# A change to a kernel

A Trainium2 kernel in raw Bass. Each change is traced through the code before it is run; then its result is given, and at the end why.

## The kernel

This version passes the check below. Parts that the changes do not touch are left out, as marked.

~~~python
import math
from contextlib import ExitStack
import numpy as np
import concourse.bass as bass
from concourse import mybir
F32 = mybir.dt.float32
F32R = mybir.dt.float32r
BF16 = mybir.dt.bfloat16
I32 = mybir.dt.int32
U8 = mybir.dt.uint8
ALU = mybir.AluOpType
ACT = mybir.ActivationFunctionType
AX = mybir.AxisListType
P = 128
D = 512
DC = D // P
HEADS = 16
HD = D // HEADS
# ... lines 19 to 21 left out
EXPERTS = 16
RANK = 32
TOK = 512
TJ = TOK // P
LN_EPS = 1e-5
GS_EPS = 1e-8
# ... lines 28 to 34 stand in the diff
SIN_MAX = 3.1415925
class Parts:
    pass
def after(eng, sem, n):
    if not isinstance(n, int) or n > 0:
        eng.wait_ge(sem, n)
def shape_constants():
    half = D // 2
    freqs = np.exp(np.arange(half, dtype=np.float32) * np.float32(-math.log(10000.0) / (half - 1)))
    out = np.zeros((P, C_COLS), np.float32)
# ... lines 45 to 51 stand in the diff
def rounds(eng, last, batch_of, first_full, last_full, emit):
    n = 0
    while n <= last:
        end = n
        while first_full <= n and end + 1 <= last_full and batch_of(end + 1) == batch_of(n):
            end += 1
        if end > n:
            with eng.Fori(n, end + 1) as i:
# ... lines 60 to 63 left out
class Chain:
    def __init__(self, eng, sem, base):
        self.eng, self.sem, self.base, self.n = eng, sem, base, 0
    def __call__(self, ins):
        self.n += 1
        ins.then_inc(self.sem, 1)
        self.eng.wait_ge(self.sem, self.base + self.n)
def setup_stage(nc, net, em):
    B = net.B
    with ExitStack() as ctx:
        def sb(name, shape, dt=F32):
            return ctx.enter_context(nc.sbuf_tensor(name, shape, dt))
        def sem(name):
            return ctx.enter_context(nc.semaphore(name))
        consts = net.consts
# ... lines 79 to 111 left out
        def _(sp):
            sp.dma_start(consts[:], net.given["shape_consts"]).then_inc(s_small, 16)
            sp.dma_start(ints[:, 0, :], rows(net.given["t_step"])).then_inc(s_small, 16)
            sp.dma_start(ints[:, 1, :], rows(net.given["domain"])).then_inc(s_small, 16)
# ... lines 116 to 124 left out
        def _(act):
# ... lines 126 to 130 left out
        def _(dve):
# ... lines 132 to 134 left out
            ident = consts[:, C_IDENT:C_IDENT + P]
# ... lines 136 to 180 left out
            for b in range(B):
# ... lines 182 to 188 left out
                for e in range(EXPERTS):
                    to = net.exp_w[:, b, :] if e == EXPERTS - 1 else wacc[:]
                    link(v.scalar_tensor_tensor(to, experts[:, e, :], hotv[:, b, e:e + 1], wacc[:], ALU.mult, ALU.add))
            for n in range(2 * B):
                b, k = divmod(n, 2)
                dve.wait_ge(s_ada, n + 1)
                to = net.ada_scale[:, b, :] if k == 0 else net.ada_shift[:, b, :]
# ... lines 196 to 201 left out
        def _(pe):
# ... lines 203 to 211 left out
def embed_weights(nc, ctx):
    def sb(name, shape, dt=F32):
        return ctx.enter_context(nc.sbuf_tensor(name, shape, dt))
# ... lines 215 to 225 left out
    em.bv = sb("em_bv", [P, D])
    em.x_in = sb("em_x_in", [P, TJ, D])
    em.gs = [sb(f"em_gs{i}", [P, 2, DC, RANK + 1]) for i in range(2)]
    em.s_x = ctx.enter_context(nc.semaphore("em_x_in_done"))
    em.s_w = ctx.enter_context(nc.semaphore("em_weights_in"))
    em.n_w = 14
    return em
def load_embed_weights(sp, net, em):
    xv = net.given["x"].rearrange("b (t j p) d -> (b t) p j d", j=TJ, p=P)
    sp.dma_start(em.x_in[:], xv[0]).then_inc(em.s_x, 16)
    sp.dma_start(em.down[:], net.given["down_WT"].rearrange("(c p) a -> p c a", p=P)).then_inc(em.s_w, 16)
    sp.dma_start(em.down_b[:], net.given["down_b"].rearrange("(p a) -> p a", a=1)).then_inc(em.s_w, 16)
    sp.dma_start(em.up[:], net.given["up_WT"]).then_inc(em.s_w, 16)
    for to, v in ((em.up_b, net.given["up_b"]), (em.gamma, net.given["ln_gamma"]), (em.beta, net.given["ln_beta"]), (em.bv, net.given["bv"])):
        sp.dma_start(to[:], rows(v)).then_inc(em.s_w, 16)
    for m, w in enumerate((net.given["U"], net.given["V"])):
        sp.dma_start(em.gs[0][:, m, :, 0:RANK], w.rearrange("(c p) r -> p c r", p=P)).then_inc(em.s_w, 16)
    for to, w in ((em.wq, net.given["Wq"]), (em.wk, net.given["Wk"]), (em.wv, net.given["Wv"])):
        sp.dma_start(to[:], w.rearrange("(c p) n -> p c n", p=P)).then_inc(em.s_w, 16)
    for k, v in enumerate((net.given["bq"], net.given["bk"])):
        sp.dma_start(em.bqk[:, k, :], v).then_inc(em.s_w, 16)
def embed_stage(nc, net, em):
    B, S = net.B, net.S
    NB = S // TOK
    NT = B * NB
    with ExitStack() as ctx:
        def sb(name, shape, dt=F32):
            return ctx.enter_context(nc.sbuf_tensor(name, shape, dt))
        def sem(name):
            return ctx.enter_context(nc.semaphore(name))
# ... lines 256 to 258 left out
        down_b, bqk, up_b, gamma, beta, bv = em.down_b, em.bqk, em.up_b, em.gamma, em.beta, em.bv
# ... lines 260 to 262 left out
        hid = sb("em_hid", [P, TOK])
        hid2 = sb("em_hid2", [P, TOK])
        res = sb("em_res", [P, TJ, D])
        x1_t = sb("em_x1_t", [P, DC, TOK])
# ... lines 267 to 273 stand in the diff
        rstd = sb("em_rstd", [P, TJ])
        gs_row = sb("em_gs_columns", [P, 2, DC, P])
        gs_norm = sb("em_gs_norms", [P, 4])
        half_of = sb("em_half", [P, 2])
# ... lines 278 to 286 left out
        ps_t = [ctx.enter_context(nc.psum_tensor(f"em_ps_t{i}", [P, 512], F32)) for i in range(4)]
        ps_m = [ctx.enter_context(nc.psum_tensor(f"em_ps_m{i}", [P, 512], F32)) for i in range(4)]
# ... lines 289 to 294 left out
        s_exp = sem("em_expert_done")
# ... lines 296 to 302 left out
        s_v_out = sem("em_v_ready")
# ... lines 304 to 312 left out
        s_qk_st = [sem(f"em_{a}_stored") for a in "qk"]
        s_v_st = sem("em_v_stored")
# ... lines 315 to 326 left out
        def drive(eng, emit):
            rounds(eng, NT, batch_of, 2, NT - 2, emit)
        block = ctx.enter_context(nc.Block())
        @block.sync
# ... lines 331 to 337 stand in the diff
                    sp.wait_ge(s_xup, n + 1)
                    sp.wait_ge(s_xt, 4 * n + 4)
                    sp.dma_start(x_in[:], xv[n + 1]).then_inc(s_x, 16)
                if n0 >= 1:
                    sp.wait_ge(s_x0, 8 * p + 8)
                    sp.dma_start(x1v[p], res[:]).then_inc(s_x1_st, 16)
                    for k, (hi, lo) in enumerate(((net.q_hi, net.q_lo), (net.k_hi, net.k_lo))):
                        sp.wait_ge(s_split, 8 * p + 4 * k + 4)
                        for to, frm in ((hi, qk_hi), (lo, qk_lo)):
# ... lines 347 to 353 stand in the diff
            sp.wait_ge(s_qk_st[1], 32 * NT)
            sp.wait_ge(s_v_st, 16 * NT)
        @block.tensor
        def _(pe):
            ident = net.consts[:, C_IDENT:C_IDENT + P]
            pe.wait_ge(s_w, 16 * n_w)
            def emit(n, n0, b):
# ... lines 361 to 371 left out
                if n0 >= 1:
                    for c in range(DC):
                        pe.wait_ge(s_x0, 8 * p + 8)
                        pe.wait_ge(s_xt_out, 4 * p + c + 1)
                        for j in range(TJ):
                            last = pe.transpose(ps_t[c][:, j * P:(j + 1) * P], res[:, j, c * P:(c + 1) * P], ident)
                        last.then_inc(s_x1t, 1)
                if n0 < NT:
# ... lines 380 to 386 left out
                    if n0 >= 2:
                        pe.wait_ge(s_v_out, 4 * (n - 2) + 4)
# ... lines 389 to 393 left out
                    pe.matmul(ps_m[1][:], net.exp_w[:, b, :], hid[:], start=True, stop=True).then_inc(s_exp, 1)
                    pe.wait_ge(s_hid2, n + 1)
                    for j in range(TJ):
                        pe.matmul(ps_m[j][:], hid2[:, j * P:(j + 1) * P], up[:], start=True, stop=True).then_inc(s_up, 1)
# ... lines 398 to 447 left out
        def _(act):
            act.wait_ge(s_w, 16 * n_w)
            def emit(n, n0, b):
# ... lines 451 to 467 left out
                if n0 >= 1:
                    for k in range(2):
                        for c in range(DC):
# ... lines 471 to 474 left out
                            act.activation(qk32[:, g % 2, :], ps_m[c][:], ACT.Identity,
                                           bias=bqk[:, k, c:c + 1]).then_inc(s_qk32, 1)
            drive(act, emit)
        @block.gpsimd
        def _(pool):
# ... lines 480 to 520 left out
        def _(dve):
# ... lines 522 to 529 left out
            def emit(n, n0, b):
                p = n - 1
                link = Chain(dve, s_link, n * 2 * (TJ + 1))
                def gs_turn(turn):
                    if n0 < 1:
                        return
                    for k in range(turn * per_turn, (turn + 1) * per_turn):
                        i = p * per_round + k
                        src, to = gs[k % 2], gs[(k + 1) % 2]
# ... lines 539 to 554 left out
                def splits(g0):
                    if n0 < 1:
                        return
                    for g in (g0, g0 + 1):
# ... lines 559 to 565 left out
                        v.scalar_tensor_tensor(qk_lo[:, k, c, :], frm, factor, qk_hi[:, k, c, :].bitcast(F32),
                                               ALU.mult, ALU.subtract).then_inc(s_split, 1)
# ... lines 568 to 577 left out
                def scaled(half):
                    factor = gamma[:] if half == 0 else net.ada_scale[:, b, :]
                    dve.wait_ge(s_rs, 2 * n + half + 1)
                    for j in range(TJ):
                        link(v.tensor_scalar(res[:, j, :], res[:, j, :], mv[:, j, 0:1], rstd[:, j:j + 1],
                                             ALU.subtract, ALU.mult))
                        v.tensor_tensor(res[:, j, :], res[:, j, :], factor, ALU.mult).then_inc(s_n1, 1)
                if n0 < NT:
                    dve.wait_ge(s_exp, n + 1)
                    if n0 >= 1:
                        dve.wait_ge(s_up, 4 * n)
                    v.tensor_scalar(hid2[:], ps_m[1][:], net.exp_bias[:, b:b + 1], None, ALU.add).then_inc(s_hid2, 1)
                    dve.wait_ge(s_xup, n + 1)
                    for j in range(TJ):
# ... lines 592 to 595 left out
                        v.tensor_tensor(res[:, j, :], ps_m[j][:], x_up[:, j, :], ALU.add).then_inc(s_res, 1)
# ... lines 597 to 610 left out
                splits(6)
                gs_turn(3)
                if n0 >= 1:
                    for j in range(TJ):
# ... lines 615 to 621 stand in the diff
                    (net.basis[:].rearrange("p c r -> p (c r)"), ps_t[0][:, 0:DC * RANK])]
            for n, (to, frm) in enumerate(ends):
                dve.wait_ge(s_end, n + 1)
                v.tensor_copy(to, frm).then_inc(s_end_out, 1)
# ... lines 626 to 979 stand in the diff
    NT = B * NB
    with ExitStack() as ctx:
        def sb(name, shape, dt=F32):
            return ctx.enter_context(nc.sbuf_tensor(name, shape, dt))
        def sem(name):
            return ctx.enter_context(nc.semaphore(name))
# ... lines 986 to 1011 left out
        ps_m = [ctx.enter_context(nc.psum_tensor(f"ff_ps_m{i}", [P, 512], F32)) for i in range(4)]
# ... lines 1013 to 1051 left out
        def _(sp):
            cxv = net.ctx.rearrange("(t j p) d -> t p j d", j=TJ, p=P)
# ... lines 1054 to 1064 left out
            def emit(n, n0, b):
                if n0 >= 2:
                    sp.wait_ge(s_f_out, n - 1)
                    sp.dma_start(fv[n - 2], feats[:]).then_inc(s_f_st, 16)
                if n0 < NT - 1:
                    sp.wait_ge(s_ct, 4 * n + 4)
                    sp.dma_start(cx[:], cxv[n + 1]).then_inc(s_cx, 16)
                    sp.wait_ge(s_res, 4 * n + 4)
                    sp.dma_start(x1[:], x1v[n + 1]).then_inc(s_x1, 16)
                if n0 >= 1 and n0 <= NT:
                    sp.wait_ge(s_x3, 4 * n)
                    sp.dma_start(x3v[n - 1], x3[:]).then_inc(s_x3_st, 16)
# ... lines 1077 to 1080 left out
        def _(pe):
            ident = net.consts[:, C_IDENT:C_IDENT + P]
# ... lines 1083 to 1167 left out
        def _(act):
# ... lines 1169 to 1213 left out
            def emit(n, n0, b):
                front, middle, tail = n0 < NT, 1 <= n0 <= NT, n0 >= 2
                if middle:
                    if n0 >= 2:
                        pool.wait_ge(s_x3, 4 * (n - 1))
                    pool.tensor_tensor(x2[:], res[:], b2[:].unsqueeze(1).broadcast_to([P, TJ, D]),
                                       ALU.add).then_inc(s_x2, 1)
                if front:
                    link = Chain(pool, s_plink, 3 + n)
                    pool.wait_ge(s_x1, 16 * (n + 1))
                    pool.tensor_tensor(x1[:], x1[:], bo[:].unsqueeze(1).broadcast_to([P, TJ, D]),
                                       ALU.add).then_inc(s_x1b, 1)
                    pool.wait_ge(s_mv, n + 1)
                    link(pool.tensor_tensor(rstd[:], mv[:, :, 1], eps[:], ALU.add))
                    pool.tensor_tensor(rstd[:], rstd[:], minus_half[:], ALU.pow).then_inc(s_rs, 1)
                    for j in range(TJ):
                        pool.wait_ge(s_n, 4 * n + j + 1)
                        pool.tensor_tensor(hn[:, j, :], hn[:, j, :], beta2[:], ALU.add).then_inc(s_hn, 1)
                if middle:
                    for j in range(TJ):
                        pool.wait_ge(s_x3, 4 * (n - 1) + j + 1)
                        pool.tensor_tensor(net.sums[:, b, :], net.sums[:, b, :], x3[:, j, :], ALU.add).then_inc(s_acc, 1)
                        pool.wait_ge(s_acc, 4 * (n - 1) + j + 1)
# ... lines 1237 to 1285 left out
def output_stage(nc, net):
    B, S = net.B, net.S
    NB = S // TOK
    GH = D // 4
# ... lines 1290 to 1292 left out
    with ExitStack() as ctx:
        def sb(name, shape, dt=F32):
            return ctx.enter_context(nc.sbuf_tensor(name, shape, dt))
        def sem(name):
            return ctx.enter_context(nc.semaphore(name))
# ... lines 1298 to 1318 left out
        s_pool = sem("ou_pooled_done")
# ... lines 1320 to 1332 left out
        def _(sp):
# ... lines 1334 to 1348 left out
            def store(m, more):
                for i in range(BUFS):
                    sp.wait_ge(s_y, (BUFS * m + i) * TJ + TJ + C_Y)
                    sp.dma_start(ov[BUFS * m + i], x3[i][:]).then_inc(s_out[i], 16)
                if more:
                    for i in range(BUFS):
                        sp.wait_ge(s_out[i], 16 * m + 16)
                        load(BUFS * (m + 1) + i, i)
# ... lines 1357 to 1364 left out
        def _(pe):
# ... lines 1366 to 1371 left out
            last.then_inc(s_pool, 1)
# ... lines 1373 to 1388 left out
        def _(act):
# ... lines 1390 to 1392 left out
            act.activation(act_in[:], ps_g[2][:, 0:B], ACT.Sigmoid, bias=gb2[:, 0:1]).then_inc(s_sig, 1)
        @block.vector
        def _(dve):
            v = nc.vector
            link = Chain(dve, s_dve, 0)
            v.nop().then_inc(s_y, C_Y)
# ... lines 1399 to 1402 left out
            link(v.tensor_tensor(resp[RANK:RANK + 1, :], resp[RANK:RANK + 1, :], extra[RANK:RANK + 1, :], ALU.add))
            dve.wait_ge(s_pool, 1)
            v.tensor_scalar(pooled[:].rearrange("p c b -> p (c b)"), ps_g[0][:, 0:DC * B], 1.0 / S, None,
                            ALU.mult).then_inc(s_pl, 1)
            dve.wait_ge(s_h1, 1)
            link(v.tensor_scalar(h1[:], ps_g[1][:, 0:B], gb1[:, 0:1], 0.0, ALU.add, ALU.max))
            v.tensor_scalar(h1[:], h1[:], gw2[:, 0:1], None, ALU.mult).then_inc(s_hr, 1)
            dve.wait_ge(s_sig, 2)
            link(v.tensor_tensor(strength[:], act_in[:], mod[:], ALU.mult))
            for b in range(B):
                last = v.tensor_scalar(resp_s[:, b, :], resp[:], strength[0:RANK + 1, b:b + 1], None, ALU.mult)
            last.then_inc(s_rs, 1)
            with dve.Fori(0, TURNS) as m:
                for i in range(BUFS):
                    dve.wait_ge(s_x3[i], 16 * m + 16)
                    for j in range(TJ):
                        dve.wait_ge(s_r, (BUFS * m + i) * TJ + j + 1)
                        v.tensor_tensor(x3[i][:, j, :], ps_r[j][:], x3[i][:, j, :], ALU.add).then_inc(s_y, 1)
def build_program(nc, t, out):
    B, S = t["x"].shape[0], t["x"].shape[1]
    def scratch(name, shape, dt=F32):
        return nc.dram_tensor(name, shape, dt, kind="Internal").ap()
    with ExitStack() as ctx:
        def sb(name, shape, dt=F32):
            return ctx.enter_context(nc.sbuf_tensor(name, shape, dt))
        net = Parts()
        net.B = B
        net.S = S
# ... lines 1431 to 1437 stand in the diff
        net.q_hi = scratch("q_hi", [D, B * S])
        net.q_lo = scratch("q_lo", [D, B * S])
        net.k_hi = scratch("k_hi", [D, B * S])
        net.k_lo = scratch("k_lo", [D, B * S])
        net.consts = sb("consts", [P, C_COLS])
        net.ident_bf = sb("ident_bf", [P, P], BF16)
        net.rot_c = sb("rot_c", [P, B, D])
        net.rot_s = sb("rot_s", [P, B, D])
        net.ada_scale = sb("ada_scale", [P, B, D])
        net.ada_shift = sb("ada_shift", [P, B, D])
        net.exp_w = sb("exp_w", [P, B, P])
        net.exp_bias = sb("exp_bias", [P, B])
        net.basis = sb("basis", [P, DC, RANK])
        net.sums = sb("sums", [P, B, D])
# ... lines 1452 to 1458 left out
def layout(inputs):
    a = {k: np.asarray(v) for k, v in inputs.items()}
    def flip(m):
        return np.ascontiguousarray(m.T)
# ... lines 1463 to 1496 left out
~~~

## The check

Each version is built for the chip and then run in the instruction-level simulator with its race detector on. The run must end, and the outputs must be finite and agree with the reference within bounds. A version can fail by a data race, a semaphore race, a deadlock, NaN or inf, wrong values, a read of memory that it has not written, or a refusal by the build. The simulator fills memory that was never written with NaN and refuses most reads of bytes that still belong to an earlier tile.

## Change 1, to the kernel above

~~~diff
--- before.py
+++ after.py
@@ -28,7 +28,7 @@
 MASKED = -1.0e38
 MAX_FLOOR = -3.0e37
 C_FREQ, C_IOTA, C_IDENT, C_STACK = 0, 2, 2 + EXPERTS, 2 + EXPERTS + P
-C_COLS = C_STACK + HD
+C_COLS = C_STACK + 2 * HD
 TWO_PI_HI, TWO_PI_MID = 6.28125, 0.0019350051879882812
 TWO_PI_LO = 2 * math.pi - TWO_PI_HI - TWO_PI_MID
 ROUND_MAGIC = 12582912.0
@@ -45,7 +45,7 @@
     out[:, C_FREQ:C_FREQ + 2] = freqs.astype(np.float32).reshape(2, P).T
     out[:, C_IOTA:C_IOTA + EXPERTS] = np.arange(EXPERTS, dtype=np.float32)
     out[:, C_IDENT:C_IDENT + P] = np.eye(P, dtype=np.float32)
-    out[:, C_STACK:C_STACK + HD] = np.tile(np.eye(HD, dtype=np.float32), (P // HD, 1))
+    out[:, C_STACK:C_STACK + 2 * HD] = np.tile(np.eye(2 * HD, dtype=np.float32), (2, 1))
     return out
 def rows(ap, n=P):
     return ap.rearrange("(a n) -> a n", a=1).broadcast_to([n, ap.shape[0]])
@@ -267,7 +267,7 @@
         qk32 = sb("em_qk32", [P, 2, TOK])
         qk_hi = sb("em_qk_hi", [P, 2, DC, TOK], F32R)
         qk_lo = sb("em_qk_lo", [P, 2, DC, TOK], F32R)
-        v_out = sb("em_v_out", [P, TJ, D])
+        v_out = sb("em_v_out", [P, HEADS, TJ, HD])
         stats = sb("em_stats", [P, TJ, 6])
         mv = sb("em_mv", [P, TJ, 2])
         wait_cell = sb("em_wait_cell", [P, 1])
@@ -331,7 +331,7 @@
         def _(sp):
             xv = net.given["x"].rearrange("b (t j p) d -> (b t) p j d", j=TJ, p=P)
             x1v = net.x1.rearrange("(t j p) d -> t p j d", j=TJ, p=P)
-            vv = net.v.rearrange("(t j p) d -> t p j d", j=TJ, p=P)
+            vv = net.v.rearrange("(t p) (h x) -> t p h x", p=P, h=HEADS)
             def emit(n, n0, b):
                 p = n - 1
                 if n0 < NT - 1:
@@ -347,7 +347,7 @@
                             tv = to.rearrange("(c p) (t n) -> t p c n", p=P, n=TOK)
                             sp.dma_start(tv[p], frm[:, k].bitcast(F32)).then_inc(s_qk_st[k], 16)
                     sp.wait_ge(s_v_out, 4 * p + 4)
-                    sp.dma_start(vv[p], v_out[:]).then_inc(s_v_st, 16)
+                    sp.dma_start(vv[p], v_out[:].rearrange("p h j d -> p h (j d)")).then_inc(s_v_st, 16)
             drive(sp, emit)
             sp.wait_ge(s_x1_st, 16 * NT)
             sp.wait_ge(s_qk_st[0], 32 * NT)
@@ -615,7 +615,8 @@
                         dve.wait_ge(s_v, 4 * p + j + 1)
                         if n0 >= 2 and j == 0:
                             dve.wait_ge(s_v_st, 16 * p)
-                        v.tensor_tensor(v_out[:, j, :], ps_m[j][:], bv[:], ALU.add).then_inc(s_v_out, 1)
+                        v.tensor_tensor(v_out[:, :, j, :], ps_m[j][:].rearrange("p (h d) -> p h d", d=HD),
+                                        bv[:].rearrange("p (h d) -> p h d", d=HD), ALU.add).then_inc(s_v_out, 1)
             drive(dve, emit)
             ends = [(vtv[:], ps_t[0][0:RANK, 0:RANK]), (u_t[:], ps_t[1][0:RANK, :]),
                     (u_top[:], ps_t[0][0:RANK, 0:RANK]), (mid[:], ps_t[1][0:RANK, 0:RANK]),
@@ -626,354 +627,278 @@
 def attention_stage(nc, net):
     B, S = net.B, net.S
     QB = S // P
-    KC = S // 512
-    HC = KC // 2
-    HALF = S // 2
-    GH = 4
-    G = HEADS // GH
     RING = 8
     PCOLS = S - 512
-    LOOPS = QB // 2
+    HALF = S // 2
+    SPAN = RING * P
+    QH = S // SPAN
+    NH = B * QH * HEADS
+    NU = NH * RING
+    KT = S // P
+    CH = S // 512
+    QUART = KT // 2
+    TB = 3
+    def place(u):
+        n, s = divmod(u, RING)
+        bq, h = divmod(n, HEADS)
+        b, qh = divmod(bq, QH)
+        return n, s, b, qh, h
     with ExitStack() as ctx:
         def sb(name, shape, dt=F32):
             return ctx.enter_context(nc.sbuf_tensor(name, shape, dt))
         def sem(name):
             return ctx.enter_context(nc.semaphore(name))
         tiles = sb("at_tiles", [P, RING, S])
-        k_st = [sb(f"at_k_stack{i}", [P, GH, S], F32R) for i in range(2)]
-        v_sb = [sb(f"at_v{i}", [P, QB, GH * HD]) for i in range(2)]
-        q_st = [sb(f"at_q_stack{i}", [P, GH, P], F32R) for i in range(2)]
+        k_st = [sb(f"at_k_stack{i}", [P, S], F32R) for i in range(2)]
+        q_st = [sb(f"at_q_stack{i}", [P, SPAN], F32R) for i in range(2)]
+        v_sb = [sb(f"at_v{i}", [P, KT, HD]) for i in range(2)]
         mask8 = [sb(f"at_mask8_{i}", [P, S], U8) for i in range(2)]
-        negm = [sb(f"at_negmask{i}", [P, S], BF16) for i in range(2)]
-        p_t = [sb(f"at_prob_t{i}", [P, S]) for i in range(2)]
-        cx_sb = [sb(f"at_ctx_parts{i}", [P, GH * P]) for i in range(2)]
-        cx_out = [sb(f"at_ctx_out{i}", [P, GH * HD]) for i in range(2)]
-        rmax = sb("at_rmax", [P, RING, 2])
-        nmax = sb("at_nmax", [P, RING])
-        wait_cell = sb("at_wait_cell", [P, RING, 2])
-        rsum = sb("at_rsum", [P, RING, 2])
-        rinv = sb("at_rinv", [P, 2, GH])
-        ps_s = ctx.enter_context(nc.psum_tensor("at_ps_s", [P, max(KC, 2) * 512], F32))
-        ps_p = [ctx.enter_context(nc.psum_tensor(f"at_ps_p{i}", [P, 512], F32)) for i in range(2)]
-        ps_c = [ctx.enter_context(nc.psum_tensor(f"at_ps_c{i}", [P, 512], F32)) for i in range(2)]
+        negm = sb("at_negmask", [P, RING, S], BF16)
+        p_t = [sb(f"at_prob_t{i}", [P, 2, KT, P]) for i in range(2)]
+        cx_sb = sb("at_ctx_parts", [P, P])
+        cx_all = sb("at_ctx_rows", [P, RING, D])
+        rmin = sb("at_rmin", [P, RING, 2])
+        rsum = sb("at_rsum", [P, RING])
+        rinv = sb("at_rinv", [P, 2])
+        ps_s = ctx.enter_context(nc.psum_tensor("at_ps_s", [P, S], F32))
+        ps_p = [ctx.enter_context(nc.psum_tensor(f"at_ps_p{i}", [P, 512], F32)) for i in range(TB)]
+        ps_c = ctx.enter_context(nc.psum_tensor("at_ps_c", [P, 512], F32))
         s_bias = [sem(f"at_bias_in{i}") for i in range(RING)]
         s_mask = [sem(f"at_mask_in{i}") for i in range(2)]
+        s_kin = [sem(f"at_k_in{i}") for i in range(2)]
         s_qin = [sem(f"at_q_in{i}") for i in range(2)]
-        s_kin = [sem(f"at_kv_in{i}") for i in range(2)]
+        s_vin = [sem(f"at_v_in{i}") for i in range(2)]
         s_nm = sem("at_negmask_ready")
         s_pool = sem("at_bias_masked")
         s_qk = sem("at_qk_done")
         s_sc = sem("at_scores_ready")
-        s_max = sem("at_max_ready")
         s_exp = sem("at_exp_ready")
-        s_pt = [sem(f"at_probs_transposed{i}") for i in range(2)]
-        s_pe = [sem(f"at_probs_t_ready{i}") for i in range(2)]
+        s_pt = [sem(f"at_probs_transposed{i}") for i in range(TB)]
+        s_pe = [sem(f"at_probs_t_ready{i}") for i in range(TB)]
         s_pv = sem("at_pv_done")
         s_cxs = sem("at_ctx_parts_ready")
         s_cxm = sem("at_ctx_summed")
         s_cxo = sem("at_ctx_ready")
-        s_dl = sem("at_dve_steps")
-        s_st = [sem(f"at_ctx_stored{i}") for i in range(2)]
-        C_NM, C_QK, C_SC, C_PE, C_PV, C_CXM, C_CXO = 2, 16, 2, 1, 2, 2, 2
-        C_PT1 = 4 * KC
-        C_ST = 16
-        def dve_takes(s, c):
-            return c % 2 == 1 and (s % 2 == 0 or c == 1)
-        def groups(eng, emit):
-            with eng.Fori(0, B) as b:
-                with eng.Fori(0, G // 2) as gp:
-                    for par in range(2):
-                        emit(b, gp * 2 + par, par, b * G + gp * 2 + par)
+        s_rv = sem("at_rinv_ready")
+        s_st = sem("at_ctx_stored")
+        def bank(u, c):
+            x = u * CH + c
+            return x % TB, x // TB
+        def dve_takes(u, c):
+            return c == 1 or (c == 3 and u % 2 == 1)
         block = ctx.enter_context(nc.Block())
         @block.sync
         def _(sp):
-            bias_v = net.given["bias"].rearrange("b h (t p) k -> (b h t) p k", p=P)
+            bias_v = net.given["bias"].rearrange("b h (t p) k -> b h t p k", p=P)
             mask_v = net.given["mask"].rearrange("b o (t p) k -> (b o t) p k", p=P)
-            kv = [a.rearrange("(g h d) (b s) -> b g d h s", h=GH, d=HD, s=S) for a in (net.k_hi, net.k_lo)]
-            qv = [a.rearrange("(g h d) (b t q) -> b g t d h q", h=GH, d=HD, b=B, q=P) for a in (net.q_hi, net.q_lo)]
-            vv = net.v.rearrange("(b t p) (g c) -> b g p t c", b=B, p=P, g=G)
-            def load_kv(par, b, g):
+            kv = [a.rearrange("(h d) (b s) -> h b d s", d=HD, s=S) for a in (net.k_hi, net.k_lo)]
+            qv = [a.rearrange("(h d) (b q s) -> h b q d s", d=HD, q=QH, s=SPAN) for a in (net.q_hi, net.q_lo)]
+            vv = net.v.rearrange("(b t p) (h x) -> b h p t x", b=B, p=P, h=HEADS)
+            def load_bias(u):
+                n, s, b, qh, h = place(u)
+                if u >= RING:
+                    for c in range(CH):
+                        k, i = bank(u - RING, c)
+                        if c >= CH - TB:
+                            sp.wait_ge(s_pt[k], i + 1)
+                sp.dma_start(tiles[:, s, :], bias_v[b, h, qh * RING + s]).then_inc(s_bias[s], 16)
+            def load_kq(n):
+                _, _, b, qh, h = place(n * RING)
+                i = n % 2
+                after(sp, s_qk, 2 * RING * (n - 1))
                 for part in range(4):
-                    sp.dma_start(k_st[par][part * HD:(part + 1) * HD].bitcast(F32), kv[part // 2][b, g]).then_inc(s_kin[par], 16)
-                sp.dma_start(v_sb[par][:], vv[b, g]).then_inc(s_kin[par], 16)
-            load_kv(0, 0, 0)
-            def emit(b, g, par, bg, lead=False):
-                def pair(it, heads=(GH, GH)):
-                    for q2 in range(2):
-                        w = bg * QB + it * 2 + q2
-                        qb = it * 2 + q2
-                        sp.wait_ge(s_qk, 8 * w + 8 - 16 + C_QK)
-                        for part in range(4):
-                            sp.dma_start(q_st[q2][part * HD:(part + 1) * HD].bitcast(F32),
-                                         qv[part % 2][b, g, qb]).then_inc(s_qin[q2], 16)
-                        sp.wait_ge(s_nm, w - 1 + C_NM)
-                        sp.dma_start(mask8[q2][:], mask_v[b * QB + qb]).then_inc(s_mask[q2], 16)
-                        for h in range(heads[q2]):
-                            u = w * GH + h
-                            r = q2 * GH + h
-                            sp.wait_ge(s_pt[1], (u - 7) * HC + C_PT1)
-                            sp.dma_start(tiles[:, r, :], bias_v[((0 if lead else bg) * GH + h) * QB + qb]).then_inc(s_bias[r], 16)
-                if lead:
-                    pair(0, (2, 0))
-                    return
-                pair(0)
-                sp.wait_ge(s_pv, bg * QB * GH + C_PV)
-                load_kv(1 - par, (b + (g + 1) // G) % B, (g + 1) % G)
-                with sp.Fori(1, LOOPS) as it:
-                    pair(it)
-            groups(sp, emit)
-            emit(0, 0, 0, B * G, lead=True)
-            sp.wait_ge(s_kin[0], 80 * (B * G // 2 + 1))
-            for q2 in range(2):
-                sp.wait_ge(s_qin[q2], 64 * (B * G * LOOPS + 1))
-                sp.wait_ge(s_mask[q2], 16 * (B * G * LOOPS + 1))
-                sp.wait_ge(s_bias[q2], 16 * (B * G * LOOPS + 1))
+                    rows_of = slice(part * HD, (part + 1) * HD)
+                    sp.dma_start(k_st[i][rows_of].bitcast(F32), kv[part // 2][h, b]).then_inc(s_kin[i], 16)
+                    sp.dma_start(q_st[i][rows_of].bitcast(F32), qv[part % 2][h, b, qh]).then_inc(s_qin[i], 16)
+            def load_v(n):
+                _, _, b, qh, h = place(n * RING)
+                after(sp, s_pv, 4 * (n - 1))
+                to = v_sb[n % 2][:].rearrange("p (t j) d -> p t (j d)", j=TJ)
+                sp.dma_start(to, vv[b, h]).then_inc(s_vin[n % 2], 16)
+            load_kq(0)
+            for u in range(RING):
+                load_bias(u)
+                if u < 2:
+                    sp.dma_start(mask8[u][:], mask_v[u]).then_inc(s_mask[u], 16)
+                else:
+                    sp.wait_ge(s_nm, u - 1)
+                    sp.dma_start(mask8[u % 2][:], mask_v[u]).then_inc(s_mask[u % 2], 16)
+            load_v(0)
+            for n in range(NH):
+                for s in range(RING):
+                    if n + 1 < NH:
+                        load_bias((n + 1) * RING + s)
+                        if s == 0:
+                            load_kq(n + 1)
+                        if s == 2:
+                            load_v(n + 1)
         @block.gpsimd
         def _(pool):
-            def masked(bg, it, s):
-                q2, h = divmod(s, GH)
-                w = bg * QB + it * 2 + q2
-                pool.wait_ge(s_bias[s], (bg * LOOPS + it) * 16 + 16)
+            for u in range(NU):
+                n, s, b, qh, h = place(u)
+                pool.wait_ge(s_bias[s], 16 * (n + 1))
                 if h == 0:
-                    pool.wait_ge(s_nm, w + 1 + C_NM)
-                pool.tensor_tensor(tiles[:, s, 0:PCOLS], tiles[:, s, 0:PCOLS], negm[q2][:, 0:PCOLS],
+                    pool.wait_ge(s_nm, (n // HEADS) * RING + s + 1)
+                pool.tensor_tensor(tiles[:, s, 0:PCOLS], tiles[:, s, 0:PCOLS], negm[:, s, 0:PCOLS],
                                    ALU.add).then_inc(s_pool, 1)
-            def emit(b, g, par, bg):
-                with pool.Fori(0, LOOPS) as it:
-                    for s in range(RING):
-                        masked(bg, it, s)
-            groups(pool, emit)
-            for s in range(2):
-                masked(B * G, 0, s)
         @block.tensor
         def _(pe):
             ident = net.consts[:, C_IDENT:C_IDENT + P]
-            stack = net.consts[:, C_STACK:C_STACK + HD]
-            pe.nop().then_inc(s_qk, C_QK)
-            pe.nop().then_inc(s_pt[1], C_PT1)
-            pe.nop().then_inc(s_pv, C_PV)
-            pe.nop().then_inc(s_cxm, C_CXM)
-            def emit(b, g, par, bg, lead=False):
-                def qk(it, s, side=par):
-                    q2, h = divmod(s, GH)
-                    w = bg * QB + it * 2 + q2
-                    u = w * GH + h
-                    if h == 0:
-                        pe.wait_ge(s_qin[q2], (bg * LOOPS + it) * 64 + 64)
-                    for a in range(2):
-                        pe.wait_ge(s_sc, 2 * (u - 1) + a + 1 + C_SC)
-                        for c in range(a * HC, (a + 1) * HC):
-                            out = ps_s[:, c * 512:(c + 1) * 512]
-                            masked = c == KC - 1
-                            last = pe.matmul(out, q_st[q2][:, h, :], k_st[side][:, h, c * 512:(c + 1) * 512],
-                                             start=True, stop=not masked)
-                            if masked:
-                                if h == 0:
-                                    pe.wait_ge(s_nm, w + 1 + C_NM)
-                                last = pe.matmul(out, net.ident_bf[:], negm[q2][:, PCOLS:S], start=False, stop=True)
-                        last.then_inc(s_qk, 1)
-                def transposes(it, s, chunks):
-                    q2, h = divmod(s, GH)
-                    u = (bg * QB + it * 2 + q2) * GH + h
-                    for c in chunks:
-                        pe.wait_ge(s_exp, 2 * u + c // HC + 1)
-                        pe.wait_ge(s_pe[c % 2], u * HC + c // 2 + C_PE)
-                        for y in range(4):
-                            last = pe.transpose(ps_p[c % 2][:, y * P:(y + 1) * P],
-                                                tiles[:, s, (4 * c + y) * P:(4 * c + y + 1) * P], ident)
-                        last.then_inc(s_pt[c % 2], 1)
-                def pv(it, s, chunks):
-                    q2, h = divmod(s, GH)
-                    w = bg * QB + it * 2 + q2
-                    u = w * GH + h
-                    for c in chunks:
-                        if h == 0 and c == 0:
-                            pe.wait_ge(s_cxo, w - 1 + C_CXO)
-                        pe.wait_ge(s_pe[c % 2], u * HC + c // 2 + 1 + C_PE)
-                        for y in range(4):
-                            t = 4 * c + y
-                            last = pe.matmul(ps_c[q2][y * HD:(y + 1) * HD, h * P:(h + 1) * P],
-                                             v_sb[par][:, t, h * HD:(h + 1) * HD], p_t[s % 2][:, t * P:(t + 1) * P],
-                                             start=(c == 0), stop=(c == KC - 1))
-                    if chunks[-1] == KC - 1:
-                        last.then_inc(s_pv, 1)
-                def parts_sum(it, q2):
-                    w = bg * QB + it * 2 + q2
-                    pe.wait_ge(s_cxs, w + 1)
-                    for h in range(GH):
-                        last = pe.matmul(ps_c[q2][:, h * HD:(h + 1) * HD], cx_sb[q2][:, h * P:(h + 1) * P], stack,
-                                         start=True, stop=True)
-                    last.then_inc(s_cxm, 1)
-                def slots(it, first, final):
-                    for s in range(RING):
-                        if final and s + 2 == RING:
-                            pe.wait_ge(s_kin[1 - par], (bg + par) * 40 + 80)
-                        qk(it + (s + 2) // RING, (s + 2) % RING, 1 - par if final and s + 2 >= RING else par)
-                        if s % GH == 1 and not (first and s < GH):
-                            if s < GH:
-                                parts_sum(it - 1, 1)
-                            else:
-                                parts_sum(it, 0)
-                        transposes(it, s, range(HC))
-                        if s > 0:
-                            pv(it, s - 1, range(HC, KC))
-                        elif not first:
-                            pv(it - 1, RING - 1, range(HC, KC))
-                        transposes(it, s, range(HC, KC))
-                        pv(it, s, range(HC))
-                    if final:
-                        pv(it, RING - 1, range(HC, KC))
-                        parts_sum(it, 1)
-                if lead:
-                    pe.wait_ge(s_kin[0], 80)
-                    qk(0, 0)
-                    qk(0, 1)
-                    return
-                slots(0, True, False)
-                if LOOPS > 2:
-                    with pe.Fori(1, LOOPS - 1) as it:
-                        slots(it, False, False)
-                slots(LOOPS - 1, False, True)
-            emit(0, 0, 0, 0, lead=True)
-            groups(pe, emit)
+            stack = net.consts[:, C_STACK:C_STACK + 2 * HD]
+            def qk(u):
+                n, s, b, qh, h = place(u)
+                if s == 0:
+                    pe.wait_ge(s_kin[n % 2], 64 * (n // 2 + 1))
+                    pe.wait_ge(s_qin[n % 2], 64 * (n // 2 + 1))
+                for a in range(2):
+                    after(pe, s_sc, 2 * (u - 1) + a + 1)
+                    for c in range(a * CH // 2, (a + 1) * CH // 2):
+                        out = ps_s[:, c * 512:(c + 1) * 512]
+                        masked = c == CH - 1
+                        last = pe.matmul(out, q_st[n % 2][:, s * P:(s + 1) * P], k_st[n % 2][:, c * 512:(c + 1) * 512],
+                                         start=True, stop=not masked)
+                        if masked:
+                            if h == 0:
+                                pe.wait_ge(s_nm, (n // HEADS) * RING + s + 1)
+                            last = pe.matmul(out, net.ident_bf[:], negm[:, s, PCOLS:S], start=False, stop=True)
+                    last.then_inc(s_qk, 1)
+            def transposes(u):
+                s = u % RING
+                pe.wait_ge(s_exp, u + 1)
+                for c in range(CH):
+                    k, i = bank(u, c)
+                    after(pe, s_pe[k], i)
+                    for y in range(4):
+                        t = 4 * c + y
+                        last = pe.transpose(ps_p[k][:, y * P:(y + 1) * P], tiles[:, s, t * P:(t + 1) * P], ident)
+                    last.then_inc(s_pt[k], 1)
+            def pv(pr, part):
+                n = pr * 2 // RING
+                if part == 0:
+                    after(pe, s_cxo, pr)
+                    if pr % 4 == 0:
+                        pe.wait_ge(s_vin[n % 2], 16 * (n // 2 + 1))
+                    for c in range(CH):
+                        k, i = bank(2 * pr + 1, c)
+                        pe.wait_ge(s_pe[k], i + 1)
+                for i in range(part * QUART // 2, (part + 1) * QUART // 2):
+                    for g in range(4):
+                        half, j = divmod(g, 2)
+                        t = half * QUART + i
+                        last = pe.matmul(ps_c[g * HD:(g + 1) * HD, 0:P], v_sb[n % 2][:, t, :], p_t[pr % 2][:, j, t, :],
+                                         start=(i == 0), stop=(i == QUART - 1))
+                if part == 1:
+                    last.then_inc(s_pv, 1)
+            def parts_sum(pr):
+                pe.wait_ge(s_cxs, pr + 1)
+                pe.matmul(ps_c[:, P:P + 2 * HD], cx_sb[:], stack, start=True, stop=True).then_inc(s_cxm, 1)
+            qk(0)
+            qk(1)
+            for u in range(NU + 4):
+                if u + 2 < NU:
+                    qk(u + 2)
+                if u % 2 == 0 and u >= 4:
+                    parts_sum((u - 4) // 2)
+                if u < NU:
+                    transposes(u)
+                if 2 <= u < NU + 2:
+                    pv((u - 2) // 2, u % 2)
         @block.scalar
         def _(act):
-            cxv = net.ctx.rearrange("(t p) (g c) -> t g p c", p=P, g=G)
-            def emit(b, g, par, bg, lead=False):
-                def exp(it, s, a):
-                    q2, h = divmod(s, GH)
-                    w = bg * QB + it * 2 + q2
-                    u = w * GH + h
-                    if a == 0:
-                        act.wait_ge(s_max, u + 1)
-                        if h == 0:
-                            act.wait_ge(s_cxo, w - 1 + C_CXO)
-                    half = tiles[:, s, a * HALF:(a + 1) * HALF]
-                    act.activation(half, half, ACT.Exp, bias=nmax[:, s:s + 1],
-                                   accum_out=rsum[:, s, a:a + 1]).then_inc(s_exp, 1)
-                def take(it, s, chunks):
-                    q2, h = divmod(s, GH)
-                    u = (bg * QB + it * 2 + q2) * GH + h
-                    for c in chunks:
-                        if dve_takes(s, c):
-                            continue
-                        act.wait_ge(s_pt[c % 2], u * HC + c // 2 + 1 + (C_PT1 if c % 2 else 0))
-                        act.wait_ge(s_pv, u - 1 + C_PV)
-                        act.activation(p_t[s % 2][:, c * 512:(c + 1) * 512], ps_p[c % 2][:],
-                                       ACT.Copy).then_inc(s_pe[c % 2], 1)
-                def parts(it, q2):
-                    w = bg * QB + it * 2 + q2
-                    act.wait_ge(s_pv, GH * w + GH + C_PV)
-                    act.wait_ge(s_cxm, w - 1 + C_CXM)
-                    act.activation(cx_sb[q2][:], ps_c[q2][:], ACT.Copy).then_inc(s_cxs, 1)
-                def store(it, q2):
-                    w = bg * QB + it * 2 + q2
-                    act.wait_ge(s_cxo, w + 1 + C_CXO)
-                    act.dma_start(cxv[b * QB + it * 2 + q2, g], cx_out[q2][:]).then_inc(s_st[q2], 16)
-                def slots(it, first, final):
-                    for s in range(RING):
-                        nxt = (it + (s + 1) // RING, (s + 1) % RING)
-                        exp(*nxt, 0)
-                        take(it, s, range(HC))
-                        if s % GH == 0 and not (first and s < GH):
-                            parts(*((it - 1, 1) if s < GH else (it, 0)))
-                        exp(*nxt, 1)
-                        take(it, s, range(HC, KC))
-                        if s % GH == 3 and not (first and s < GH):
-                            store(*((it - 1, 1) if s < GH else (it, 0)))
-                    if final:
-                        parts(it, 1)
-                        store(it, 1)
-                if lead:
-                    exp(0, 0, 0)
-                    exp(0, 0, 1)
-                    return
-                slots(0, True, False)
-                if LOOPS > 2:
-                    with act.Fori(1, LOOPS - 1) as it:
-                        slots(it, False, False)
-                slots(LOOPS - 1, False, True)
-            emit(0, 0, 0, 0, lead=True)
-            groups(act, emit)
-            for q2 in range(2):
-                act.wait_ge(s_st[q2], 16 * B * G * LOOPS + C_ST)
+            cxv = net.ctx.rearrange("(b q t p) c -> (b q) p t c", p=P, t=RING, q=QH)
+            mask_v = net.given["mask"].rearrange("b o (t p) k -> (b o t) p k", p=P)
+            def exp(u):
+                s = u % RING
+                act.wait_ge(s_sc, 2 * u + 2)
+                act.activation(tiles[:, s, :], tiles[:, s, :], ACT.Exp, bias=rmin[:, s, 1:2], scale=-1.0,
+                               accum_out=rsum[:, s:s + 1]).then_inc(s_exp, 1)
+            def take(u, c):
+                k, i = bank(u, c)
+                pr, j = divmod(u, 2)
+                after(act, s_pv, pr - 1)
+                act.wait_ge(s_pt[k], i + 1)
+                act.activation(p_t[pr % 2][:, j, 4 * c:4 * c + 4, :].rearrange("p t q -> p (t q)"), ps_p[k][:],
+                               ACT.Copy).then_inc(s_pe[k], 1)
+            def parts(pr):
+                act.wait_ge(s_pv, pr + 1)
+                act.activation(cx_sb[:], ps_c[:, 0:P], ACT.Copy).then_inc(s_cxs, 1)
+            exp(0)
+            for u in range(NU + 7):
+                n, s, b, qh, h = place(u)
+                if u % 2 == 0 and 4 <= u < NU + 4:
+                    parts((u - 4) // 2)
+                if u + 1 < NU:
+                    exp(u + 1)
+                if u < NU:
+                    for c in range(CH):
+                        if not dve_takes(u, c):
+                            take(u, c)
+                if u < NU - RING and h == HEADS - 1:
+                    w = (n // HEADS + 1) * RING + s
+                    act.wait_ge(s_nm, w - 1)
+                    act.dma_start(mask8[s % 2][:], mask_v[w]).then_inc(s_mask[s % 2], 16)
+                if u % 2 == 0 and u >= 6:
+                    pr = (u - 6) // 2
+                    if (pr // 4) % HEADS == HEADS - 1:
+                        act.wait_ge(s_cxo, pr + 1)
+                        of = slice(2 * (pr % 4), 2 * (pr % 4) + 2)
+                        act.dma_start(cxv[pr // (4 * HEADS)][:, of, :], cx_all[:, of, :]).then_inc(s_st, 16)
+            act.wait_ge(s_st, 16 * 4 * B * QH)
         @block.vector
         def _(dve):
             v = nc.vector
-            v.nop().then_inc(s_nm, C_NM)
-            v.nop().then_inc(s_sc, C_SC)
-            v.nop().then_inc(s_pe[0], C_PE)
-            v.nop().then_inc(s_pe[1], C_PE)
-            v.nop().then_inc(s_cxo, C_CXO)
-            v.nop().then_inc(s_st[0], C_ST)
-            v.nop().then_inc(s_st[1], C_ST)
-            def emit(b, g, par, bg, lead=False):
-                def convert(it, q2):
-                    dve.wait_ge(s_mask[q2], (bg * LOOPS + it) * 16 + 16)
-                    v.tensor_scalar(negm[q2][:], mask8[q2][:], MASKED, None, ALU.mult).then_inc(s_nm, 1)
-                def scores(it, s, a):
-                    q2, h = divmod(s, GH)
-                    u = (bg * QB + it * 2 + q2) * GH + h
-                    if a == 0:
-                        dve.wait_ge(s_pool, u + 1)
-                    else:
-                        dve.wait_ge(s_sc, 2 * u + 1 + C_SC)
-                    dve.wait_ge(s_qk, 2 * u + a + 1 + C_QK)
-                    half = tiles[:, s, a * HALF:(a + 1) * HALF]
-                    v.memset(wait_cell[:, s, a:a + 1], 0.0)
-                    v.tensor_tensor_reduce(out=half, in0=ps_s[:, a * HALF:(a + 1) * HALF], in1=half, scale=1.0,
-                                           scalar=MAX_FLOOR if a == 0 else rmax[:, s, 0:1], op0=ALU.add, op1=ALU.max,
-                                           accum_out=rmax[:, s, a:a + 1]).then_inc(s_sc, 1)
-                    if a == 1:
-                        dve.wait_ge(s_sc, 2 * u + 2 + C_SC)
-                        v.tensor_scalar(nmax[:, s:s + 1], rmax[:, s, 1:2], -1.0, None, ALU.mult).then_inc(s_max, 1)
-                def take(it, s, chunks):
-                    q2, h = divmod(s, GH)
-                    u = (bg * QB + it * 2 + q2) * GH + h
-                    for c in chunks:
-                        if not dve_takes(s, c):
-                            continue
-                        dve.wait_ge(s_pt[c % 2], u * HC + c // 2 + 1 + (C_PT1 if c % 2 else 0))
-                        dve.wait_ge(s_pv, u - 1 + C_PV)
-                        v.tensor_copy(p_t[s % 2][:, c * 512:(c + 1) * 512], ps_p[c % 2][:]).then_inc(s_pe[c % 2], 1)
-                def context(it, q2):
-                    w = bg * QB + it * 2 + q2
-                    link = Chain(dve, s_dl, w * 2)
-                    dve.wait_ge(s_cxm, w + 1 + C_CXM)
-                    sums = rsum[:, q2 * GH:(q2 + 1) * GH, :]
-                    link(v.tensor_tensor(rinv[:, q2, :], sums[:, :, 0], sums[:, :, 1], ALU.add))
-                    link(v.reciprocal(rinv[:, q2, :], rinv[:, q2, :]))
-                    dve.wait_ge(s_st[q2], (bg * LOOPS + it) * 16 + C_ST)
-                    v.tensor_tensor(cx_out[q2][:].rearrange("p (h d) -> p h d", h=GH),
-                                    ps_c[q2][:, 0:GH * HD].rearrange("p (h d) -> p h d", h=GH),
-                                    rinv[:, q2, :].unsqueeze(2).broadcast_to([P, GH, HD]), ALU.mult).then_inc(s_cxo, 1)
-                def slots(it, first, final):
-                    for s in range(RING):
-                        nxt = (it + (s + 2) // RING, (s + 2) % RING)
-                        scores(*nxt, 0)
-                        take(it, s, range(HC))
-                        scores(*nxt, 1)
-                        if nxt[1] % GH == 1:
-                            convert(nxt[0] + nxt[1] // GH, 1 - nxt[1] // GH)
-                        take(it, s, range(HC, KC))
-                        if s % GH == 2 and not (first and s < GH):
-                            context(*((it - 1, 1) if s < GH else (it, 0)))
-                    if final:
-                        context(it, 1)
-                if lead:
-                    convert(0, 0)
-                    for s in range(2):
-                        scores(0, s, 0)
-                        scores(0, s, 1)
-                    convert(0, 1)
-                    return
-                slots(0, True, False)
-                if LOOPS > 2:
-                    with dve.Fori(1, LOOPS - 1) as it:
-                        slots(it, False, False)
-                slots(LOOPS - 1, False, True)
-            emit(0, 0, 0, 0, lead=True)
-            groups(dve, emit)
+            def convert(w):
+                i = w % 2
+                dve.wait_ge(s_mask[i], 16 * (w // 2 + 1))
+                v.tensor_scalar(negm[:, w % RING, :], mask8[i][:], MASKED, None, ALU.mult).then_inc(s_nm, 1)
+            def scores(u, a):
+                s = u % RING
+                if a == 0:
+                    dve.wait_ge(s_pool, u + 1)
+                else:
+                    dve.wait_ge(s_sc, 2 * u + 1)
+                dve.wait_ge(s_qk, 2 * u + a + 1)
+                half = tiles[:, s, a * HALF:(a + 1) * HALF]
+                v.tensor_tensor_reduce(out=half, in0=ps_s[:, a * HALF:(a + 1) * HALF], in1=half, scale=-1.0,
+                                       scalar=-MAX_FLOOR if a == 0 else rmin[:, s, 0:1], op0=ALU.add, op1=ALU.min,
+                                       accum_out=rmin[:, s, a:a + 1]).then_inc(s_sc, 1)
+            def take(u, c):
+                k, i = bank(u, c)
+                pr, j = divmod(u, 2)
+                after(dve, s_pv, pr - 1)
+                dve.wait_ge(s_pt[k], i + 1)
+                v.tensor_copy(p_t[pr % 2][:, j, 4 * c:4 * c + 4, :].rearrange("p t q -> p (t q)"),
+                              ps_p[k][:]).then_inc(s_pe[k], 1)
+            def context(pr):
+                n, s, b, qh, h = place(2 * pr)
+                dve.wait_ge(s_cxm, pr + 1)
+                v.reciprocal(rinv[:], rsum[:, s:s + 2]).then_inc(s_rv, 1)
+                after(dve, s_st, 16 * (4 * (n // HEADS - 1) + s // 2 + 1))
+                dve.wait_ge(s_rv, pr + 1)
+                v.tensor_tensor(cx_all[:, s:s + 2, h * HD:(h + 1) * HD],
+                                ps_c[:, P:P + 2 * HD].rearrange("p (j d) -> p j d", j=2),
+                                rinv[:].unsqueeze(2).broadcast_to([P, 2, HD]), ALU.mult).then_inc(s_cxo, 1)
+            convert(0)
+            convert(1)
+            for u in range(2):
+                scores(u, 0)
+                scores(u, 1)
+            for w in range(2, RING):
+                convert(w)
+            for u in range(NU + 5):
+                n, s, b, qh, h = place(u)
+                if u + 2 < NU:
+                    scores(u + 2, 0)
+                if u < NU and dve_takes(u, 1):
+                    take(u, 1)
+                if u % 2 == 0 and 4 <= u < NU + 4:
+                    context((u - 4) // 2)
+                if u + 2 < NU:
+                    scores(u + 2, 1)
+                if u < NU and dve_takes(u, 3):
+                    take(u, 3)
+                if u < NU - RING and h == HEADS - 1:
+                    convert((n // HEADS + 1) * RING + s)
 def ffn_stage(nc, net):
     B, S = net.B, net.S
     NB = S // TOK
@@ -1431,7 +1356,7 @@
         net.out = out
         net.given = t
         net.x1 = scratch("x1", [B * S, D])
-        net.v = scratch("v", [B * S, D])
+        net.v = scratch("v", [B * S // TJ, TJ * D])
         net.ctx = scratch("ctx", [B * S, D])
         net.x3 = scratch("x3", [B * S, D])
         net.feats = scratch("feats", [RANK, B * S])
~~~

### Trace

1. Hunks, in diff order.
   - `C_COLS`, `shape_constants`: the stack constant grows from 32 to 64 columns, `np.eye(64)` tiled twice.
   - Embed: `v_out` becomes `[P, HEADS, TJ, HD]`. `vv`, its store and the DVE write change to match.
   - Attention: one head × 1024 queries per `n`, eight units `u` per `n`, all unrolled. SBUF buffers are re-sized; `ps_p` has three banks and `ps_c` one. `nmax`, `wait_cell` and the priming nops go. Scores are negated, and one exp serves a unit. `cx_all` collects rows, and its stores share one `s_st`.
   - Build: `net.v` becomes `[B*S//4, 4*D]`.

2. Size. The layout fits S = 2048 (old `ps_s` four banks plus four). B is not printed; B = 2 is used for numbers. Then CH = 4, KT = 16, QH = 2, NH = 64, NU = 512. PSUM: 4 + 3 + 1 = 8 banks. Attention SBUF in KiB: tiles 64, k 16, q 8, v 4, mask8 4, negm 32, p_t 32, cx_sb 0.5, cx_all 16, so about 176.5. The old set is 64+64+16+4+4+8+16+4+1 = 181. The stage shrinks.

3. V layout. Embed writes row t*128+p, column h*128+j*32+d, for token t*512+j*128+p. The load fills `v_sb` through `"p (t j) d -> p t (j d)"`, so key tile is 4t+j and token is kt*128+p. They agree. The DVE operands are all `[128,16,32]`, and `s_v_st` at 16*p still guards reuse.

4. Stack. PV writes partition g*32+d, g = 2*half+j. `stack[p,m]` is 1 where p%64 == m, so output column j*32+d adds the two halves. `context` reads it with `"p (j d)"`. Correct. Other users of these constants lie in left-out lines.

5. Does `parts_sum` with `start=True` clear an open PV group? It clears bits over the whole bank. PE at even u runs `parts_sum((u-4)//2)`, then PV part 0; odd u runs part 1. At u=4: sum pair 0, open pair 1; u=5 closes pair 1; u=6 sums it. No group is open at a sum. The four g groups sit in different quadrants, which the Trainium skill's page on PSUM calls independent.

6. `ps_c` collisions. ACT copies after `s_pv >= pr+1`; PE sums after `s_cxs >= pr+1`; DVE reads after `s_cxm >= pr+1`; PE opens the next pair after `s_cxo >= pr`. One engine at a time. `cx_sb` is rewritten only after that chain.

7. Scores. With scale -1 applied to the sum, the tile holds -score and `rmin` holds -max; exp takes -1*tile + rmin = score - max. Start value 3e37 mirrors `MAX_FLOOR`. The exact place of `scale` in `tensor_tensor_reduce` is not stated. The removed `wait_cell` memset carried no wait; half 1 still waits `s_sc >= 2u+1` before reading its pointer scalar, and exp waits 2u+2. Whether that memset served the builder cannot be seen.

8. Transposed banks. u=0: chunks 0..3 use banks 0,1,2,0. Chunk 3 has i=1 and waits `s_pe[0] >= 1`, ACT's take of chunk 0. u=1 chunk 0 is x=4, bank 1, i=1, waiting on DVE's take(0,1). ACT and DVE both increment `s_pe[k]`, but take i+1 needs a transpose that waited on take i, so increments are serial. PV pair 0 waits on unit 1's four chunks, covering all three banks and so unit 0. `p_t` reuse waits `s_pv >= pr-1`.

9. Tiles and statistics. `load_bias(8)` waits for chunks 1, 2, 3 of unit 0; chunk 3 covers chunk 0's bank. Pool, scores and exp follow in turn. exp(8) overwrites `rsum[:,0]` after scores(8,1) in DVE iteration 6; context(0) ran in iteration 4. `rmin` is guarded through exp, transposes, bias load and pool.

10. K, Q, V loads. `load_kq(2)` waits `s_qk >= 16`, all of n=0. `load_v(2)` waits `s_pv >= 4`, all four pairs of n=0. Each wait asks for the full total of its parity.

11. Masks. SP loads w=0..7, ACT from w=8 after `s_nm >= 7`, when convert(6) freed `mask8[0]`. DVE convert(8) in iteration 120 follows scores(122,0), hence pool and qk of unit 120. qk(128) waits `s_nm >= 9`. One mask load per parity is in flight.

12. Cycle? At iteration u: PE qk(u+2) needs DVE iteration u-1; ACT parts needs PE u-1; `parts_sum` needs ACT parts; transposes need takes of u-1 and ACT's take(u,0); context follows DVE take(u,1), whose transpose precedes the PV waiting for it. No cycle. Tail: PE's last sum is u=514, pair 255; DVE and ACT match. ACT at u=518 has pr=256, head index 0, so no stray store; the last is pr=255 at u=516.

13. Stores of `cx_all`. ACT issues pr=60,61,62,63 at u=126,128,130,132, each `.then_inc(s_st, 16)`. ACT waits only `s_cxo` before each, never the previous store. DVE in context(64), iteration 132, executes `after(dve, s_st, 16 * (4 * (n // HEADS - 1) + s // 2 + 1))` = 16 and then overwrites `cx_all[:, 0:2, 0:32]`, which store 60 reads. Is 16 proof that store 60 is complete? Stores 61 and 62 can be in flight on the same semaphore. The Trainium skill's DMA page says each participating engine posts its own +1, completion is not FIFO per issuing engine, and two in-flight DMAs on one semaphore can together fill a wait. So, unless something else shows store 60 complete, increments of 61 and 62 can meet the 16 while part of 60 still reads.

14. Does any other line order them? The context(64) chain waits on `s_cxm`, not on any store, but DVE's convert(15) waits for the mask load that ACT issues behind store 60 on its queue, which likely covers store 60. context(65) waits 32 with 62 and 63 possibly in flight, and no such load follows store 61. The old code had `s_st[q2]` per buffer with one store in flight each. Only the closing wait of 256 is a full total. The fault stays open.

15. Weighing. Layout, arithmetic, bank use and progress trace clean. The exposed spot is the shared `s_st` with partial waits such as 32 and 48 while several stores may be outstanding; the later write to `cx_all` rests on it. Stores have about six iterations to finish, so values would probably be right, and a detector that trusts one queue's order would let it pass. A check on which increments can meet a wait should flag it first. Forecast: a semaphore race, with moderate confidence.

Verdict before the run: it fails with a semaphore race (chance of passing: 42 in 100).

### Result

The version failed with a semaphore race.

~~~text
SemaphoreRace: DVE (I-38877) waits for semaphore $178 at_ctx_stored >= 32, which can be met by Activation (I-33077) (incremented it to 32) and also by Activation (I-33123) (incremented it to 64): on hardware the wait may pass after either.
~~~

## Trying a fix

Steps 13 and 14 found it. `at_ctx_stored >= 32` is the DVE wait for slot pair 1 in the second block. The Activation increments to 32 and 64 are the second and fourth stores, unordered among themselves. Each slot pair needs its own semaphore, including at the closing wait.

~~~diff
--- before.py
+++ after.py
@@ -681,5 +681,5 @@
         s_cxo = sem("at_ctx_ready")
         s_rv = sem("at_rinv_ready")
-        s_st = sem("at_ctx_stored")
+        s_st = [sem(f"at_ctx_stored{i}") for i in range(RING // 2)]
         def bank(u, c):
             x = u * CH + c
@@ -843,6 +843,7 @@
                         act.wait_ge(s_cxo, pr + 1)
                         of = slice(2 * (pr % 4), 2 * (pr % 4) + 2)
-                        act.dma_start(cxv[pr // (4 * HEADS)][:, of, :], cx_all[:, of, :]).then_inc(s_st, 16)
-            act.wait_ge(s_st, 16 * 4 * B * QH)
+                        act.dma_start(cxv[pr // (4 * HEADS)][:, of, :], cx_all[:, of, :]).then_inc(s_st[pr % 4], 16)
+            for i in range(RING // 2):
+                act.wait_ge(s_st[i], 16 * B * QH)
         @block.vector
         def _(dve):
@@ -874,5 +875,5 @@
                 dve.wait_ge(s_cxm, pr + 1)
                 v.reciprocal(rinv[:], rsum[:, s:s + 2]).then_inc(s_rv, 1)
-                after(dve, s_st, 16 * (4 * (n // HEADS - 1) + s // 2 + 1))
+                after(dve, s_st[s // 2], 16 * (n // HEADS))
                 dve.wait_ge(s_rv, pr + 1)
                 v.tensor_tensor(cx_all[:, s:s + 2, h * HD:(h + 1) * HD],
~~~

Store pr uses index pr % 4, which equals s // 2 in `context(pr)`. The next store on that index follows `s_cxo`, which DVE raises only after waiting for the previous one, so one is in flight and 16 per block is the full total. The stage gains three semaphores, 36 in all, and no SBUF. The `scale=-1.0` placement and the dropped `wait_cell` memset could still hide a second fault, but the store race itself should be gone. Chance of passing: 84 in 100.

The patched version passed the check.

The run confirms that four semaphores remove the reported race and that no second fault stops the check; the patched version was not run on a chip. The patch cures the fault: the stores of different slot pairs may still overlap, and each wait counts stores of its own pair only. It gives up no part of the change and costs three semaphores. The printed lines show no other place to mend.

## Why change 1 failed

For a wait for at least a count, an uncounted increment is safe if it is ordered after the wait or after the increments counted; the fourth store's here is ordered after neither. The message applies that rule, and the Trainium skill's DMA page supports it for stores in flight together. Before the change, the next store on an `s_st[q2]` needed an `s_cxo` that DVE raised only after waiting for the previous one. A chip could overwrite `cx_all` while a store still reads it (not run).

The trace in hindsight. The forecast of a semaphore race was right. Step 13 decided it, with step 14 reaching the very wait named: "context(65) waits 32 with 62 and 63 possibly in flight". A false statement: step 14, "Only the closing wait of 256 is a full total". Pair 67 (s = 6) waits for 64, all four stores issued by then, and the first s = 6 wait of each later block is a full total too. Step 13 worked out the wait at 16, while the message names 32. Step 2's B = 2 is an assumption, and step 7 left `scale` and the removed `wait_cell` open; the patched version keeps both as they are and passes, which settles them for the simulator. Step 4's other users of the constants rest on left-out lines.

To carry over. When a change gathers several DMAs on one semaphore, check at every wait each increment that it does not count: it must be ordered after the wait or after the increments that the wait counts, unless the waiter already knows those to have landed. Where one is ordered after neither, the wait does not prove that the earlier DMAs finished.
